# A change to a kernel

A Trainium2 kernel in raw Bass. Each change is traced through the code before it is run; then its result is given, and at the end why.

## The inputs

From the reference program:

~~~python
kernel_name = 'mk_decoder_postln_d1_seqx_r8_e7f242'
~~~

The reference program's inputs, by name, type and shape:

~~~text
x: float32 [32, 128, 128]
ctx_1024: float32 [32, 77, 128]
L0_attn_Wq: float32 [128, 128]
L0_attn_bq: float32 [128]
L0_attn_Wk: float32 [128, 128]
L0_attn_bk: float32 [128]
L0_attn_Wv: float32 [128, 128]
L0_attn_bv: float32 [128]
L0_attn_Wo: float32 [128, 128]
L0_attn_bo: float32 [128]
L0_xattn_W_Q: float32 [16, 128, 64]
L0_xattn_W_K: float32 [16, 128, 64]
L0_xattn_W_V: float32 [16, 128, 64]
L0_xattn_W_O: float32 [1024, 128]
L0_ffn_Wr: float32 [128, 8]
L0_ffn_W1: float32 [8, 128, 512]
L0_ffn_b1: float32 [8, 512]
L0_ffn_W2: float32 [8, 512, 128]
L0_ffn_b2: float32 [8, 128]
~~~

## The kernel

This version passes the check below. Parts that the changes do not touch are left out, as marked.

~~~python
from collections import namedtuple
from contextlib import ExitStack
import concourse.bass as bass
from concourse import mybir
ALU = mybir.AluOpType
ACT = mybir.ActivationFunctionType
AX = mybir.AxisListType
F32 = mybir.dt.float32
F32R = mybir.dt.float32r
BF16 = mybir.dt.bfloat16
I32 = mybir.dt.int32
P = 128
B = 32
# ... lines 14 to 20 left out
E = 8
F = 512
FC = F // P
LISTED = E - 1
DENSE = E - 1
# ... lines 26 to 30 left out
ROW = P + E
# ... lines 32 to 87 left out
TOPK = max(4, -(-2 * TOKENS // E))
# ... lines 89 to 112 left out
    bank = bank_of(at, name)
# ... lines 114 to 129 left out
def wait_apart(eng, sem, count, passed):
    wait(eng, sem, count)
    if not isinstance(count, int):
        eng.sem_inc(passed, 1)
# ... lines 134 to 143 left out
def decoder_layer(nc, x, ctx_1024, ctx_rest, WqWkWo, Wv, bqkv, bo, W_Q, W_K, W_V, W_O, Wr, W1, b1, W2, b2, out):
    ctx = ExitStack()
    with ctx:
        def sb(name, shape, dt=F32):
            return ctx.enter_context(nc.sbuf_tensor(name, shape, dt))
        def sem(name):
            return ctx.enter_context(nc.semaphore(name))
        PS = ctx.enter_context(nc.psum_tensor("PS", [P, 8, 512], F32))
# ... lines 152 to 180 left out
        b2b = sb("b2b", [P, E, P])
        wr = sb("wr", [P, E])
        b1T = sb("b1T", [P, E * FC])
# ... lines 184 to 231 left out
        logits = sb("logits", [P, B, E])
        gates = sb("gates", [P, B, E])
# ... lines 234 to 248 left out
        thr8 = sb("thr8", [E, E])
        thrb = sb("thrb", [P, E])
        before = sb("before", [P, P], BF16)
        beforef = sb("beforef", [P, P])
        onesb = sb("onesb", [P, P], BF16)
        keep = sb("keep", [P, E, 2 * B])
        taken = sb("taken", [P, E, 2, B], BF16)
        totals = sb("totals", [P, 2 * E * B])
        slot = sb("slot", [P, E, 2, B])
        slot2 = sb("slot2", [P, E, 2, B])
        sloti = sb("sloti", [P, E, B], I32)
        slotlo = sb("slotlo", [P, E, B], I32)
        slothi = sb("slothi", [P, E, B], I32)
        iota = sb("iota", [P, P], I32)
        iotab = sb("iotab", [P, B], I32)
        iotap = sb("iotap", [P, 1], I32)
        pcol = sb("pcol", [P, 1])
        hot8 = sb("hot8", [P, B, SB], BF16)
        tokens = sb("tokens", [P, 2, B, SB], BF16)
        iota8 = sb("iota8", [P, P, B // 4], BF16)
        slotlo0 = sb("slotlo0", [P, B], BF16)
        idx = sb("idx", [P, E, SB], I32)
        zeros = sb("zeros", [P, 2 * P])
        stf = sb("stf", [P, B, 6])
        mvf = sb("mvf", [P, B, 2])
        vef = sb("vef", [P, B])
        rsf = sb("rsf", [P, B])
        nmf = sb("nmf", [P, B])
        w1d = sb("w1d", [P, F])
        w2d = sb("w2d", [P, FC, P])
        weight = sb("weight", [P, B])
        self_in = sem("self_in")
        heads_in = [sem(f"heads_in{k}") for k in range(3)]
        wo_in = sem("wo_in")
        wv_in = sem("wv_in")
        small_in = sem("small_in")
        route_in = sem("route_in")
        x_in = [sem(f"x_in{k}") for k in range(2)]
        c_in = sem("c_in")
        consts = sem("consts")
        setup_full = sem("setup_full")
        setup_dve = sem("setup_dve")
        setup_act = sem("setup_act")
        full = [sem(f"ring_full{k}") for k in range(RING_BANKS)]
        free = [sem(f"ring_free{k}") for k in range(RING_BANKS)]
        ct_hi = sem("ct_hi")
        ct_lo = sem("ct_lo")
        cmain_done = sem("cmain_done")
        passed_pool = sem("passed_pool")
        cr_in = sem("cr_in")
        cr_hi = sem("cr_hi")
        cr_lo = sem("cr_lo")
        rest_out = sem("rest_out")
        rest_in = [sem(f"rest_in{k}") for k in range(2)]
        self_full = sem("self_full")
        self_free = sem("self_free")
        s2_full = sem("s2_full")
        s2_free = sem("s2_free")
        cmax_done = sem("cmax_done")
        cexp_done = sem("cexp_done")
        csum_done = sem("csum_done")
        crcp_done = sem("crcp_done")
        pn_done = sem("pn_done")
        smin_done = sem("smin_done")
        bq_done = sem("bq_done")
        sexp_done = sem("sexp_done")
        srcp_done = sem("srcp_done")
        xbo_done = sem("xbo_done")
        ln1_steps = sem("ln1_steps")
        ln2_steps = sem("ln2_steps")
        r2_done = sem("r2_done")
        var1 = sem("var1")
        rstd1 = sem("rstd1")
        var2 = sem("var2")
        rstd2 = sem("rstd2")
        x1_done = sem("x1_done")
        x2_done = sem("x2_done")
        stored = [sem(f"stored{k}") for k in range(2)]
        passed_dve = sem("passed_dve")
        passed_sp = sem("passed_sp")
        chain = sem("chain")
        attended = sem("attended")
        w1_in = sem("w1_in")
        w2_in = sem("w2_in")
        g_sub = sem("g_sub")
        g_exp = sem("g_exp")
        gates_done = sem("gates_done")
        wd_in = sem("wd_in")
        dense_full = sem("dense_full")
        dense_out = sem("dense_out")
        dense_added = sem("dense_added")
        group_done = sem("group_done")
        b2b_in = sem("b2b_in")
        columns_done = sem("columns_done")
        iota8_done = sem("iota8_done")
        gates_stored = sem("gates_stored")
        gatesT_full = sem("gatesT_full")
        counted = sem("counted")
        summed = sem("summed")
        thr8_done = sem("thr8_done")
        thrb_full = sem("thrb_full")
        taken_done = sem("taken_done")
        prefix_full = sem("prefix_full")
        onehot_done = sem("onehot_done")
        tokens_done = sem("tokens_done")
        list_full = sem("list_full")
        idx_done = sem("idx_done")
        gathered = [[sem(f"gathered{b}_{h}") for h in range(SB)] for b in range(3)]
        xeT_full = sem("xeT_full")
        xeT_done = sem("xeT_done")
        hid_full = sem("hid_full")
        hid_done = sem("hid_done")
        ye_full = sem("ye_full")
        ye_added = sem("ye_added")
        ye_done = sem("ye_done")
        cleared = sem("cleared")
        scattered = [sem(f"scattered{k}") for k in range(2)]
        fin_x = sem("fin_x")
        landed_in = [sem(f"landed_in{c}") for c in range(B // 4)]
        landed_added = sem("landed_added")
        last_by_pool = sem("last_by_pool")
        fin_var = sem("fin_var")
        fin_rstd = sem("fin_rstd")
        fin_shifted = sem("fin_shifted")
        fin_done = sem("fin_done")
        fin_pool = sem("fin_pool")
        fin_dve = sem("fin_dve")
        out_done = sem("out_done")
        table = nc.dram_tensor("table", [TOKENS, ROW], F32, kind="Internal").ap()
        spread = [nc.dram_tensor(f"spread{e}", [TOKENS, P], F32, kind="Internal").ap() for e in range(LISTED)]
        rest = nc.dram_tensor("rest", [PAIRS // PHASES, 2 * PHASES, HEADS, KEYS_REST, P], F32, kind="Internal").ap()
        rest_pairs = rest.rearrange("r (q e) (c h) k d -> (r q) (h k) e c d", e=2, c=2)
        to_clear = [t.rearrange("(q p e) d -> q p (e d)", q=PAIRS, p=P) for t in spread]
        def ring_wait_free(eng, at, name):
            wait(eng, free[bank_of(at, name)], fills_before(at, name))
        def ring_wait_full(eng, at, name):
            wait(eng, full[bank_of(at, name)], fills_before(at, name) + 1)
        def ring_wait_copied(eng, at, name):
            wait(eng, free[bank_of(at, name)], fills_before(at, name) + 1)
        HID_BANKS = (5, 6)
        def hidden_before(e):
            return FC * IN_ROUTING + 2 * FC * e + FC * sum(e > k for k in TAIL)
        TAIL = {1: IN_ROUTING, 2: IN_ROUTING + 1}
        CONSTS = 21
        SETUP = [("M", g) for g in range(4)] + [("fold", 0)] + [("N", g) for g in range(4)]
        SETUP_BANK = [0, 1, 2, 0, 1, 2, 0, 1, 2]
        FOLD = SETUP.index(("fold", 0))
        N_FIRST = FOLD + 1
        def setup_wait_copied(eng, k):
            if k in DVE_UNITS:
                eng.wait_ge(setup_dve, DVE_UNITS.index(k) + 1)
            else:
                eng.wait_ge(setup_act, ACT_UNITS.index(k) + 1)
        def setup_copy(k, copy):
            kind, g = SETUP[k]
            src = PS[:, SETUP_BANK[k], :]
            if kind == "fold":
                copy(wvo[:, :, :].rearrange("p a b -> p (a b)"), src[:, 0:2 * P], 1.0)
            else:
                hi, lo = [t.rearrange("p (b i a) d -> p b a i d", a=2, i=4)[:, g // 2, g % 2, :, :]
                          for t in (MT if kind == "M" else NN)]
                copy((hi, lo), src.rearrange("p (i d) -> p i d", d=P), CROSS_SCALE if kind == "M" else 1.0)
        ACT_UNITS = list(range(len(SETUP)))
        DVE_UNITS = [k for k, (kind, _) in enumerate(SETUP) if kind in "MN"]
        def values_pair(at):
            return (at.first + 1) % 2
        def heads_by_dve(at, h):
            return at.first == -1 and h % 8 in FIRST_HEADS_BY_DVE
        def head_copy(at, h, copy):
            name = ("A", h)
            odd = A_SLOT[(at.first // 2 * 2 + 3) % PHASES]
            if at.first % 2:
                odd = A_SLOT[(at.first + 2) % PHASES]
            src = ring[bank_of(at, name)][:, 0:4 * KEYS].rearrange("p (q e k) -> p q e k", q=2, e=2)
            dst = A.rearrange("p (s e) n -> p s e n", e=2)[:, 0:3:odd, :, h * KEYS:(h + 1) * KEYS]
            if odd == 1:
                dst = A.rearrange("p (s e) n -> p s e n", e=2)[:, 0:2, :, h * KEYS:(h + 1) * KEYS]
            copy(name, dst, src)
# ... lines 427 to 439 left out
        def _(sp):
# ... lines 441 to 522 left out
            sp.dma_start(b2b[:, :, :].rearrange("p e d -> p (e d)"),
                         b2.rearrange("(a e) d -> a (e d)", a=1).to_broadcast([P, E * P])).then_inc(b2b_in, 16)
# ... lines 525 to 553 left out
        def _(pool):
# ... lines 555 to 569 left out
            pool.iota(groupi[:, :], [[1, P]], base=0, channel_multiplier=E - 1).then_inc(consts, 1)
# ... lines 571 to 676 left out
        def _(act):
# ... lines 678 to 693 left out
            def step(at):
# ... lines 695 to 706 left out
                def logits_copy():
                    copy(at, "LG", logits[:, bass.ds(2 * (p - 1), 2), :].rearrange("p e n -> p (e n)"),
                         bank("LG")[:, 0:2 * E])
# ... lines 710 to 869 left out
        def _(dve):
# ... lines 871 to 883 left out
            dve.tensor_scalar(groupi[:, :], groupi[:, :], E - 1, None, ALU.bitwise_and).then_inc(chain, 1)
# ... lines 885 to 904 left out
            def gates_shifted(a, z):
                link(dve.tensor_reduce(gmax[:, a:z], logits[:, a:z, :], AX.X, ALU.max))
                dve.tensor_tensor(gates[:, a:z, :], logits[:, a:z, :], gmax[:, a:z].unsqueeze(2).to_broadcast([P, z - a, E]),
                                  ALU.subtract).then_inc(g_sub, 1)
            def gates_divided(a, z):
# ... lines 910 to 912 left out
                dve.tensor_tensor(gates[:, a:z, :], gates[:, a:z, :], grcp[:, a:z].unsqueeze(2).to_broadcast([P, z - a, E]),
# ... lines 914 to 1018 left out
                        copy(name, rest_half(name), ring[bank_of(at, name)][0:REST, :])
                if cross:
                    cross_sum(0)
                if runs("ahead", first):
                    wait(dve, ct_hi, nth + 2)
                    dve.tensor_tensor(cT[1][:, :], cin[:, :], cT[0][:, :].bitcast(F32),
                                      ALU.subtract).then_inc(ct_lo, 1)
                if runs("rest 1", first):
                    rest_keys(turn + 2)
                if prep:
                    self_min()
                if post:
                    second_stats(p - 1, 1, 1 - parity)
                if runs("values", first):
                    for u in VALUES_BY_DVE if first else ():
                        halves_of(at, ("VO", u), copy_half)
                if cross:
                    cross_max(1)
                if post:
                    second_norm(p - 1, 1, 1 - parity, nth - 1)
                if first == PAIRS:
                    gates_divided(0, B - 4)
                if cross:
                    cross_sub(1)
                if first == 0:
                    halves_of(at, ("VO first", 3), copy_half)
                    halves_of(at, ("VO", 1), copy_half)
                if prep:
                    first_norm()
                if cross:
                    cross_sum(1)
                if first == PAIRS - 1:
                    ring_wait_copied(dve, At(PAIRS - 2, PAIRS - 2, None, None), "LG")
                    gates_shifted(0, B - 4)
                if prep:
                    first_normed()
                if cross:
                    second_stats(p, 0, parity)
                    second_norm(p, 0, parity, nth - parity)
            attention_steps(dve, step)
            ring_wait_copied(dve, At(PAIRS, PAIRS, PAIRS // 2, None), "LG")
            gates_shifted(B - 4, B)
            gates_divided(B - 4, B)
            dve.wait_ge(gatesT_full, 1)
            link(dve.tensor_copy(gatesT[:, :], PS[:, 0, 0:2 * P]))
            columns = PS[:, 0, 2 * P:3 * P].bitcast(I32)
            dve.tensor_copy(columns, iota[:, :]).then_inc(columns_done, 1)
            for r in range(ROUNDS):
                now = pattern[:, 0, :] if r == 0 else cand[:, r % 2, :]
                for j in range(3):
                    i = dve.tensor_scalar(above[:, j, :], gatesT[:, :], now[:, j:j + 1].bitcast(F32), None,
                                          ALU.is_ge, ALU.add, accum_out=count[:, r % 2, j:j + 1])
                i.then_inc(counted, 1)
                dve.tensor_tensor(nextpat[:, :], pattern[:, r + 1, :], now[:, 3:4].to_broadcast([P, 4]),
                                  ALU.bitwise_xor)
                dve.wait_ge(summed, r + 1)
                link(dve.tensor_scalar(passed[:, :], PS[:, 0, 3 * P:3 * P + 7], float(TOPK), None, ALU.is_ge, ALU.add,
                                       accum_out=npassed[:, :]))
                link(dve.scalar_tensor_tensor(
                    out=cand[:, (r + 1) % 2, :], in0=npassed[:, :].bitcast(I32).to_broadcast([P, 4]),
                    scalar=shifts[:, r:r + 1], in1=nextpat[:, :],
                    op0=ALU.logical_shift_left if r < LEFTS else ALU.logical_shift_right, op1=ALU.bitwise_xor))
            dve.tensor_scalar(thr8[:, :], ident[0:E, 0:E], cand[0:E, ROUNDS % 2, 3:4].bitcast(F32), None,
                              ALU.mult).then_inc(thr8_done, 1)
            dve.wait_ge(thrb_full, 1)
            link(dve.tensor_copy(thrb[:, :], PS[:, 0, 3 * P + 8:3 * P + 8 + E]))
            g = gates[:, :, :].rearrange("p b e -> p e b")
            t = thrb[:, :].unsqueeze(2).to_broadcast([P, E, B])
            def take(a, z):
                dve.tensor_tensor(taken[:, a:z, 0, :], g[:, a:z, :], t[:, a:z, :], ALU.is_gt)
                dve.tensor_tensor(taken[:, a:z, 1, :], g[:, a:z, :], t[:, a:z, :], ALU.is_equal).then_inc(taken_done, 1)
            def slots(a, z):
                dve.wait_ge(prefix_full, 1 if a == 0 else 2)
                earlier, whole = [PS[:, 4, 2 * B * k:2 * B * (k + 1)] if a == 0 else PS[:, 3 + k, 2 * B * a:2 * B * z]
                                  for k in range(2)]
                flat = "p e a b -> p (e a b)"
                part = slice(2 * B * a, 2 * B * z)
                link(dve.tensor_tensor_scan(totals[:, part], keep[:, :, :].rearrange("p n b -> p (n b)")[:, part],
                                            whole, 0.0, ALU.mult, ALU.add))
                link(dve.tensor_tensor(slot2[:, a:z, :, :].rearrange(flat), earlier, totals[:, part], ALU.add))
                link(dve.scalar_tensor_tensor(out=slot[:, a:z, :, :].rearrange(flat),
                                              in0=slot2[:, a:z, :, :].rearrange(flat), scalar=-NONE,
                                              in1=taken[:, a:z, :, :].rearrange(flat), op0=ALU.add, op1=ALU.mult))
                link(dve.scalar_tensor_tensor(out=sloti[:, a:z, :], in0=slot[:, a:z, 0, :], scalar=NONE,
                                              in1=slot[:, a:z, 1, :], op0=ALU.add, op1=ALU.add))
                if a:
                    dve.tensor_scalar(slotlo[:, a:z, :], sloti[:, a:z, :], P - 1, None, ALU.bitwise_and)
                link(dve.tensor_scalar(slothi[:, a:z, :], sloti[:, a:z, :], 7, None, ALU.logical_shift_right))
                if a == 0:
                    link(dve.scalar_tensor_tensor(out=slotlo0[:, :], in0=slothi[:, 0, :], scalar=-float(P), in1=sloti[:, 0, :],
                                                  op0=ALU.mult, op1=ALU.add))
            def one_hots(e):
                if e:
                    dve.wait_ge(list_full, e)
                link(dve.tensor_tensor(hot8[:, :, :], slothi[:, e, :].unsqueeze(2).to_broadcast([P, B, SB]),
                                       iota[:, 0:SB].unsqueeze(1).to_broadcast([P, B, SB]), ALU.is_equal))
                dve.tensor_tensor(tokens[:, 0, :, :], hot8[:, :, :],
                                  iotab[:, :].unsqueeze(2).to_broadcast([P, B, SB]), ALU.mult)
                dve.tensor_scalar(tokens[:, 1, :, :], hot8[:, :, :], pcol[:, 0:1], None, ALU.mult).then_inc(tokens_done, 1)
                if e == 0:
                    dve.wait_ge(iota8_done, 1)
                for q in range(4):
                    b = B // 4 * q
                    if e == 0:
                        dve.tensor_tensor(onehot0[:, q, :, :], iota8[:, :, :],
                                          slotlo0[:, b:b + B // 4].unsqueeze(1).to_broadcast([P, P, B // 4]),
                                          ALU.is_equal).then_inc(onehot_done, 1)
                        continue
                    dve.tensor_tensor(onehot[:, b:b + B // 4, :], columns.unsqueeze(1).to_broadcast([P, B // 4, P]),
                                      slotlo[:, e, b:b + B // 4].unsqueeze(2).to_broadcast([P, B // 4, P]),
                                      ALU.is_equal).then_inc(onehot_done, 1)
            def make_idx(e):
                dve.wait_ge(list_full, e + 1)
                with nc.allow_low_precision(reason="numbers of tokens are whole and below 2 ** 24"):
                    dve.tensor_reduce(idx[:, e, :], PS[:, 7, 0:2 * SB].rearrange("p (a s) -> p s a", a=2), AX.X,
                                      ALU.add).then_inc(idx_done, 1)
            def last_results():
                e = LISTED - 1
                dve.wait_ge(scattered[e % 2], 16 * SB * (e // 2))
                for n in range(SB):
                    dve.wait_ge(ye_full, blocks_through(e, n))
                    y = y_bank(e, n // 4, n % 4)
                    dve.tensor_tensor(y, y, b2b[:, e, :], ALU.add).then_inc(ye_added, 1)
                    dve.wait_ge(ye_added, blocks_through(e, n))
                    dve.wait_ge(gathered[e % 3][n], 16 * (e // 3 + 1))
                    dve.tensor_scalar(ye[:, e % 2, n, :], y, xg[:, e % 3, n, P + e:P + e + 1], None,
                                      ALU.mult).then_inc(ye_done, 1)
            def results(e, h):
                if e >= 2:
                    dve.wait_ge(scattered[e % 2], 16 * SB * (e // 2))
                dve.wait_ge(ye_full, 2 * e + h + 1)
                y = PS[:, 1 + h, :].rearrange("p (s d) -> p s d", d=P)
                dve.tensor_tensor(y, y, b2b[:, e:e + 1, :].to_broadcast([P, 4, P]), ALU.add).then_inc(ye_added, 1)
                dve.wait_ge(ye_added, 2 * e + h + 1)
                for s in range(4 * h, 4 * h + 4):
                    dve.wait_ge(gathered[e % 3][s], 16 * (e // 3 + 1))
                dve.tensor_tensor(ye[:, e % 2, 4 * h:4 * h + 4, :], y,
                                  xg[:, e % 3, 4 * h:4 * h + 4, P + e:P + e + 1].to_broadcast([P, 4, P]),
                                  ALU.mult).then_inc(ye_done, 1)
            added = [0]
            def dense_add(g, landed_before):
                if g == 0:
                    dve.wait_ge(fin_x, 16)
                    dve.wait_ge(b2b_in, 16)
                dve.wait_ge(dense_out, g + 1)
                if landed_before:
                    dve.wait_ge(landed_added, landed_before)
                four = xall[:, 4 * g:4 * g + 4, :]
                link(dve.tensor_tensor(four, four, b2b[:, DENSE:DENSE + 1, :].to_broadcast([P, 4, P]), ALU.add))
                for b in range(4 * g, 4 * g + 4):
                    i = dve.scalar_tensor_tensor(out=fin[:, b, :], in0=xall[:, b, :], scalar=weight[:, b:b + 1],
                                                 in1=fin[:, b, :], op0=ALU.mult, op1=ALU.add)
                i.then_inc(dense_added, 1)
                added[0] += 1
            def add_landed(e, first, last):
                if e == 0 and first == 0:
                    dve.wait_ge(fin_x, 16)
                if added[0]:
                    dve.wait_ge(dense_added, added[0])
                for c in range(first, last):
                    dve.wait_ge(landed_in[c], 16 * (e + 1))
                    if e:
                        dve.wait_ge(landed_added, B // 4 * (e - 1) + c + 1)
                    dve.tensor_tensor(fin[:, 4 * c:4 * c + 4, :], fin[:, 4 * c:4 * c + 4, :],
                                      landed[:, 4 * c:4 * c + 4, :], ALU.add).then_inc(landed_added, 1)
            take(0, 1)
            slots(0, 1)
# ... lines 1186 to 1197 stand in the diff
                results(e, 0)
                if e + 3 < LISTED:
                    make_idx(e + 3)
                if e >= 2:
                    add_landed(e - 2, 0, B // 8)
                results(e, 1)
                if e >= 2:
                    add_landed(e - 2, B // 8, B // 4)
                if e < 2:
                    for k in range(IN_ROUTING // 2 * e, IN_ROUTING // 2 * (e + 1)):
                        dense_add(k, 0)
                if e - 1 in TAIL:
                    dense_add(TAIL[e - 1], B // 4 * (e - 1))
            add_landed(LISTED - 3, 0, B // 4)
            last_results()
            add_landed(LISTED - 2, 0, B // 4)
            def fin_shift(c):
                dve.wait_ge(fin_rstd, c + 1)
                dve.scalar_tensor_tensor(out=nmf[:, 4 * c:4 * c + 4],
                                         in0=mvf[:, 4 * c:4 * c + 4, 0:1].rearrange("p b a -> p (b a)"), scalar=-1.0,
                                         in1=rsf[:, 4 * c:4 * c + 4], op0=ALU.mult, op1=ALU.mult).then_inc(fin_shifted, 1)
            dve.wait_ge(landed_added, B // 4 * (LISTED - 1))
            for c in range(B // 4):
                if c in LAST_BY_POOL:
                    dve.wait_ge(last_by_pool, LAST_BY_POOL.index(c) + 1)
                else:
                    dve.wait_ge(landed_in[c], 16 * LISTED)
                    link(dve.tensor_tensor(fin[:, 4 * c:4 * c + 4, :], fin[:, 4 * c:4 * c + 4, :],
                                           landed[:, 4 * c:4 * c + 4, :], ALU.add))
                for b in range(4 * c, 4 * c + 4):
                    i = dve.bn_stats(stf[:, b, :], fin[:, b, :])
                link(i)
                for b in range(4 * c, 4 * c + 4):
                    i = dve.bn_aggr(mvf[:, b, :], stf[:, b, :])
                link(i)
                dve.tensor_scalar(vef[:, 4 * c:4 * c + 4], mvf[:, 4 * c:4 * c + 4, 1:2].rearrange("p b a -> p (b a)"), EPS,
                                  None, ALU.add).then_inc(fin_var, 1)
                if c:
                    fin_shift(c - 1)
            fin_shift(B // 4 - 1)
            for b in (B - 2, B - 1):
                i = dve.tensor_scalar(fin[:, b, :], fin[:, b, :], mvf[:, b, 0:1], rsf[:, b:b + 1],
                                      ALU.subtract, ALU.mult)
            i.then_inc(fin_dve, 1)
        @block.tensor
        def _(pe):
            pe.wait_ge(consts, 2)
            def keep_warm(n, bank=7):
                for _ in range(n):
                    pe.matmul(PS[:, bank, 0:P], ones[:, :], ones[:, :], start=True, stop=True)
            keep_warm(WARM)
            pe.wait_ge(consts, 4)
            def set_up_unit(k):
                kind, g = SETUP[k]
                for earlier in range(k - 1, -1, -1):
                    if SETUP_BANK[earlier] == SETUP_BANK[k]:
                        setup_wait_copied(pe, earlier)
                        break
                bank = PS[:, SETUP_BANK[k], :]
                if kind == "fold":
                    pe.wait_ge(small_in, 16 * 2)
                    pe.wait_ge(wv_in, 16)
                    pe.matmul(bank[:, 0:P], wv[:, :], wT[:, 2, :], start=True, stop=True)
                    pe.matmul(bank[:, P:2 * P], bcol[:, 2:3].to_broadcast([P, P]), wT[:, 2, :], start=True, stop=False)
                    i = pe.matmul(bank[:, P:2 * P], ones[0:1, :], brow[0:1, 0:P], start=False, stop=True)
                else:
                    if g == 0:
                        for w in ((0, 1) if kind == "M" else (2,)):
                            pe.wait_ge(heads_in[w], 16)
                        if kind == "N":
                            pe.wait_ge(wo_in, 16)
                    lo = DK * (g % 2)
                    for j in range(4):
                        c = 4 * (g // 2) + j
                        lhsT = wheadsT[lo:lo + DK, 1 if kind == "M" else 2, c, :]
                        rhs = wheadsT[lo:lo + DK, 0, c, :] if kind == "M" else won[lo:lo + DK, c, :]
                        i = pe.matmul(bank[:, j * P:(j + 1) * P], lhsT, rhs, start=True, stop=True)
                i.then_inc(setup_full, 1)
            def step(at):
                p, first, nth, turn = at
# ... lines 1278 to 1330 left out
                def router():
                    bank = unit("LG")
                    ring_wait_copied(pe, at, "x2T")
                    for e in range(2):
                        i = pe.matmul(bank[:, e * E:(e + 1) * E], x2T[:, e, :], wr[:, :], start=True, stop=True)
# ... lines 1336 to 1446 left out
                    done(i, "x2T")
                if prep and cross:
                    self_values()
                if ahead:
                    heads(mine[3:6])
                if cross:
                    keep_warm(LAST_WARM[2] if alone else 0)
                    cross_out(0, parity)
                if runs("rest 1", first):
                    wait(pe, cr_lo, turn + 2)
                    rest_values(("rest", 0))
                    rest_values(("rest", 1))
                if runs("rest 2", first):
                    rest_values(("rest", 2))
                    rest_values(("rest", 3))
                if ahead:
                    heads(mine[6:8])
                if runs("values", first):
                    values(("VO", 2))
                if prep:
                    x1_transposes()
                if runs("values", first):
                    values(("VO", 3))
                if post:
                    router()
            attention_steps(pe, step)
            for k in range(RING_BANKS):
                n = sum(runs(stage, q) for q in range(-2, PAIRS + 1) for j, (_, stage) in enumerate(UNITS[q % PHASES])
                        if j % RING_BANKS == k)
                pe.wait_ge(free[k], n)
            def dense_hidden(k, g, h, c):
                if k >= len(HID_BANKS):
                    pe.wait_ge(hid_done, k - len(HID_BANKS) + 1)
                pe.matmul(PS[:, HID_BANKS[k % len(HID_BANKS)], :], w1d[:, c * P:(c + 1) * P],
                          xall[:, 4 * g:4 * g + 4, :].rearrange("p b t -> p (b t)"), start=True, stop=True).then_inc(hid_full, 1)
            def dense_result(k, g, h, s):
                if s == 0:
                    pe.wait_ge(hid_done, k)
                    if g >= 2:
                        pe.wait_ge(dense_out, g - 1)
                for c in range(FC):
                    i = pe.matmul(PS[:, 1 + h, s * P:(s + 1) * P], hid[:, c, 512 * h + s * P:512 * h + (s + 1) * P],
                                  w2d[:, c, :], start=(c == 0), stop=(c == FC - 1))
                if s == 3:
                    i.then_inc(dense_full, 1)
            done_so_far = [0]
            def dense(n):
                for k in range(done_so_far[0], done_so_far[0] + n):
                    g, j = divmod(k - FC, 2 * FC)
                    if k < FC:
                        dense_hidden(k, 0, 0, k)
                    elif g == IN_ROUTING - 1:
                        dense_result(FC * (g + 1), g, g % 2, j)
                    elif j % 2 == 0:
                        dense_hidden(FC * (g + 1) + j // 2, g + 1, (g + 1) % 2, j // 2)
                    else:
                        dense_result(FC * (g + 1), g, g % 2, j // 2)
                done_so_far[0] += n
            pe.wait_ge(consts, CONSTS)
            pe.wait_ge(gates_done, 2)
            for g in range(2):
                i = pe.transpose(PS[:, 0, g * P:(g + 1) * P],
                                 gates[:, B // 2 * g:B // 2 * (g + 1), :].rearrange("p b e -> p (b e)"), ident[:, :])
            i.then_inc(gatesT_full, 1)
            pe.wait_ge(wd_in, 16 * 2)
            dense(2)
            pe.wait_ge(group_done, 1)
            pe.wait_ge(columns_done, 1)
            for r in range(ROUNDS):
                pe.wait_ge(counted, r + 1)
                pe.matmul(PS[:, 0, 3 * P:3 * P + 7], group[:, :], count[:, r % 2, :], start=True, stop=True).then_inc(summed, 1)
                if r < ROUNDS - 1:
                    dense(2)
            pe.wait_ge(thr8_done, 1)
            pe.matmul(PS[:, 0, 3 * P + 8:3 * P + 8 + E], ones[0:E, :], thr8[:, :], start=True, stop=True).then_inc(thrb_full, 1)
            def prefix(a, z):
                pe.wait_ge(taken_done, 1 if a == 0 else 2)
                t = taken[:, a:z, :, :].rearrange("p e a b -> p (e a b)")
                earlier, whole = [PS[:, 4, 2 * B * k:2 * B * (k + 1)] if a == 0 else PS[:, 3 + k, 2 * B * a:2 * B * z]
                                  for k in range(2)]
# ... lines 1527 to 1533 stand in the diff
                    pe.wait_ge(idx_done, e)
                for b in range(B):
                    if b % (B // 4) == 0:
                        pe.wait_ge(onehot_done, 4 * e + b // (B // 4) + 1)
# ... lines 1538 to 1544 stand in the diff
                if e:
                    pe.wait_ge(xeT_done, 2 * (e - 1) + h + 1)
                for s in range(4):
                    pe.wait_ge(gathered[e % 3][4 * h + s], 16 * (e // 3 + 1))
                    i = pe.transpose(PS[:, 3 + h, s * P:(s + 1) * P], xg[:, e % 3, 4 * h + s, 0:P], ident[:, :])
                i.then_inc(xeT_full, 1)
            def hidden(e, h):
                pe.wait_ge(xeT_done, 2 * e + h + 1)
                for c in range(FC):
                    k = hidden_before(e) + FC * h + c
                    pe.wait_ge(hid_done, k - len(HID_BANKS) + 1)
                    pe.matmul(PS[:, HID_BANKS[k % len(HID_BANKS)], :], w1[:, e, c * P:(c + 1) * P], xeT[:, 512 * h:512 * h + 512],
                              start=True, stop=True).then_inc(hid_full, 1)
            def second_layer(e, h):
                if e < LISTED - 1:
                    pe.wait_ge(hid_done, hidden_before(e) + FC * (h + 1))
                if e == LISTED - 1:
                    pe.wait_ge(ye_done, 2 * e)
                elif e:
                    pe.wait_ge(ye_done, 2 * (e - 1) + h + 1)
                if e == 0:
                    pe.wait_ge(dense_out, IN_ROUTING - 1 + h)
                if e - 1 in TAIL and h:
                    pe.wait_ge(dense_out, TAIL[e - 1] + 1)
                for s in range(4):
                    if e == LISTED - 1 and h:
                        pe.wait_ge(ye_done, blocks_through(e, s))
                    if e == LISTED - 1 and s == 2:
                        pe.wait_ge(xeT_done, 2 * (e + 1))
                    for c in range(FC):
                        if e == LISTED - 1 and s == 0:
                            pe.wait_ge(hid_done, hidden_before(e) + FC * h + c + 1)
                        i = pe.matmul(y_bank(e, h, s), hid[:, c, (4 * h + s) * P:(4 * h + s + 1) * P],
                                      w2[:, e, c, :], start=(c == 0), stop=(c == FC - 1))
                    if e == LISTED - 1:
                        i.then_inc(ye_full, 1)
                if e < LISTED - 1:
# ... lines 1582 to 1588 stand in the diff
            pe.wait_ge(w2_in, 16)
            transpose_rows(0, 0)
            for e in range(LISTED):
                hidden(e, 0)
                if e == 0:
                    transpose_rows(0, 1)
                    make_list(2)
                if e - 1 in TAIL:
                    pe.wait_ge(ye_done, 2 * e)
                    for s in range(4):
                        dense_result(hidden_before(e), TAIL[e - 1], 1, s)
                if e < LISTED - 1:
                    hidden(e, 1)
                    second_layer(e, 0)
                else:
                    transpose_rows(e, 1)
                    second_layer(e, 0)
                    hidden(e, 1)
                if e + 1 < LISTED:
                    transpose_rows(e + 1, 0)
                if e + 1 < LISTED - 1:
                    transpose_rows(e + 1, 1)
                if e + 3 < LISTED:
                    make_list(e + 3)
                second_layer(e, 1)
                if e in TAIL:
                    for c in range(FC):
                        dense_hidden(hidden_before(e) + 2 * FC + c, TAIL[e], 1, c)
def laid_out(inputs):
    import numpy as _np
    a = {name: _np.asarray(value) for name, value in inputs.items()}
    x = a["x"].reshape(PAIRS, 2, P, P)
    heads = {name: a[f"L0_xattn_{name}"].reshape(HEADS // 2, 2, P, DK).transpose(1, 3, 0, 2).reshape(P, HEADS // 2, P)
             for name in ("W_Q", "W_K", "W_V")}
    return {
        "x": _np.stack([x.transpose(0, 2, 1, 3), x.transpose(0, 3, 1, 2)], axis=2),
        "ctx_1024": a["ctx_1024"].reshape(B // 4, 4, KEYS, P).transpose(0, 3, 1, 2).reshape(B // 4, P, 4 * KEYS),
        "ctx_rest": a["ctx_1024"][:, KEYS_MAIN:, :].reshape(PAIRS // PHASES, 2 * PHASES, KEYS_REST, P).transpose(
            0, 3, 1, 2).reshape(PAIRS // PHASES, P, REST),
        "WqWkWo": _np.stack([a["L0_attn_Wq"].T, a["L0_attn_Wk"].T, a["L0_attn_Wo"].T], axis=1),
        "Wv": a["L0_attn_Wv"],
        "bqkv": _np.stack([a["L0_attn_bq"], a["L0_attn_bk"], a["L0_attn_bv"]], axis=1),
        "bo": a["L0_attn_bo"],
        "W_Q": heads["W_Q"],
        "W_K": heads["W_K"],
        "W_V": heads["W_V"],
        "W_O": a["L0_xattn_W_O"].reshape(HEADS // 2, P, P).transpose(1, 0, 2),
        "Wr": a["L0_ffn_Wr"],
        "W1": a["L0_ffn_W1"].transpose(1, 0, 2),
        "b1": a["L0_ffn_b1"].reshape(E * FC, P).T,
        "W2": a["L0_ffn_W2"].reshape(E, FC, P, P).transpose(2, 0, 1, 3),
        "b2": a["L0_ffn_b2"],
    }
def kernel(**inputs):
    import numpy as _np
    import concourse.bacc as _bacc
    from concourse import mybir as _mybir
    from concourse.bass_utils import run_bass_kernel_spmd as _run
    nc = _bacc.Bacc("TRN2", target_bir_lowering=False, num_devices=1)
    arrays, args = {}, []
    for name, value in laid_out(inputs).items():
        a = _np.ascontiguousarray(value)
        arrays[f"in_{name}"] = a
        args.append(nc.dram_tensor(f"in_{name}", a.shape, _mybir.dt.from_np(a.dtype), kind="ExternalInput").ap())
    args.append(nc.dram_tensor("out_x", (P, B, P), F32, kind="ExternalOutput").ap())
    decoder_layer(nc, *args)
    r = _run(nc, [arrays], core_ids=[0])
    return _np.ascontiguousarray(r.results[0]["out_x"].transpose(1, 0, 2))
~~~

## The check

Each version is built for the chip and then run in the instruction-level simulator with its race detector on. The run must end, and the outputs must be finite and agree with the reference within bounds. A version can fail by a data race, a semaphore race, a deadlock, NaN or inf, wrong values, a read of memory that it has not written, or a refusal by the build. The simulator fills memory that was never written with NaN and refuses most reads of bytes that still belong to an earlier tile.

## Change 1, to the kernel above

~~~diff
--- before.py
+++ after.py
@@ -1186,12 +1186,14 @@
             one_hots(0)
             take(1, E)
             make_idx(0)
-            slots(1, E)
+            slots(1, 2)
+            one_hots(1)
+            make_idx(1)
+            slots(2, E)
             link(dve.scalar_tensor_tensor(out=weight[:, :], in0=sloti[:, DENSE, :], scalar=float(TOPK),
                                           in1=g[:, DENSE, :], op0=ALU.is_lt, op1=ALU.mult))
-            for e in range(1, 3):
-                one_hots(e)
-                make_idx(e)
+            one_hots(2)
+            make_idx(2)
             for e in range(LISTED - 1):
                 if e + 3 < LISTED:
                     one_hots(e + 3)
@@ -1527,7 +1529,7 @@
                 pe.matmul(earlier, before[:, :], t, start=True, stop=True)
                 pe.matmul(whole, onesb[:, :], t, start=True, stop=True).then_inc(prefix_full, 1)
             prefix(0, 1)
-            dense(4)
+            dense(2)
             def make_list(e):
                 pe.wait_ge(tokens_done, e + 1)
                 if e:
@@ -1538,7 +1540,7 @@
                     one = onehot[:, b, :] if e else onehot0[:, b // (B // 4), :, b % (B // 4)]
                     i = pe.matmul(PS[:, 7, 0:2 * SB], one, tokens[:, :, b, :],
                                   start=(b == 0), stop=(b == B - 1))
-                    if e < 2 and b in (B // 4 - 1, 3 * B // 4 - 1):
+                    if e == 1 and b in (B // 4 - 1, 3 * B // 4 - 1):
                         dense(1)
                 i.then_inc(list_full, 1)
             def transpose_rows(e, h):
@@ -1582,7 +1584,7 @@
                     i.then_inc(ye_full, 1)
             make_list(0)
             prefix(1, E)
-            dense(7)
+            dense(8)
             make_list(1)
             dense(FC * 2 * IN_ROUTING - done_so_far[0])
             pe.wait_ge(w1_in, 16)
~~~

### Trace

1. The hunks, in order.
   - DVE: `slots(1, E)` splits into `slots(1, 2)` and `slots(2, E)`, with `one_hots(1)` and `make_idx(1)` moved between them. `weight` and `one_hots(2)`, `make_idx(2)` follow. This touches PSUM banks 3, 4, 7 and 0, slot*, hot8, tokens, onehot, idx, and prefix_full, list_full, tokens_done, onehot_done, idx_done.
   - PE: `dense(4)` becomes `dense(2)` after `prefix(0, 1)`.
   - PE: the `dense(1)` inside `make_list` now runs only for e == 1.
   - PE: `dense(7)` becomes `dense(8)` after `prefix(1, E)`. Dense work touches banks 1, 2, 5, 6, hid_full, hid_done, dense_full, dense_out.

2. Dense counts. `done_so_far` carries the unit number, and the last call is `dense(FC * 2 * IN_ROUTING - done_so_far[0])`, so the total is unchanged. Up to make_list(1) the old order issued 4 + 2 + 7 = 13 units after the rounds, and the new one issues 2 + 0 + 8 = 10; the final call takes 3 more. Unit order, bank `k % 2` and hid_full order are the same. The two units inside make_list(1) write banks other than 7, so the accumulation group in bank 7 keeps its bits: the Trainium skill (PSUM) gives a start matmul a zero region of only its own bank. This closes for values.

3. Can the new DVE order block?
   - DVE does `take(1, E)` (taken_done 2), then make_idx(0) waits list_full 1.
   - PE make_list(0) needs tokens_done 1 and onehot_done 1 to 4, all issued before by one_hots(0). Then prefix(1, E) needs taken_done 2, already issued, and raises prefix_full to 2.
   - DVE slots(1, 2) waits prefix_full 2. one_hots(1) waits list_full 1 and raises tokens_done to 2 and onehot_done to 8.
   - PE make_list(1) waits idx_done 1, tokens_done 2, onehot_done 5 to 8, and raises list_full to 2; make_idx(1) passes.
   - slots(2, E) waits prefix_full 2, already reached.
   - one_hots(2) waits list_full 2.

   No cycle appears in printed lines; the ACT side of hid_done is left out, but its unit order is unchanged.

4. Slices in the split. For (1, 2), `part` is 64:128; earlier is `PS[:, 3, 64:128]` and whole is `PS[:, 4, 64:128]`. For (2, 8), `part` is 128:512 in both banks. Does the scan change when cut? It runs `totals = keep * state + whole` from 0.0. The contents of keep are left out; its shape [P, E, 2 * B] is one run per expert, and slots(0, 1) already starts an expert afresh, so a cut on an expert edge is consistent. sloti and slothi for expert 1 are linked before hot8 reads them. slotlo for expert 1 precedes the linked slothi on the same engine, and one_hots(1) has several linked or waited instructions before its first onehot. `weight` reads sloti[:, 7, :], written in slots(2, E) before it and linked. These close.

5. Buffers reused by one_hots(1). hot8 and tokens are rewritten after list_full 1, when make_list(0) has finished reading them. `columns` in bank 0 was written before the rounds, and PE's last bank 0 write is the thrb matmul, which DVE awaited with thrb_full. This is closed by those waits.

6. Banks 3 and 4 after the split. PE writes them in prefix(1, E). Who writes them next? `transpose_rows(e, h)` does `pe.transpose(PS[:, 3 + h, s * P:(s + 1) * P], ...)`: for (0, 0) it covers bank 3, columns 0 to 511, and for (0, 1) bank 4, columns 0 to 511. Is each ordered after DVE's reads by slots?
   - Previously, PE's make_list(1) waited onehot_done 5 to 8. Those came from one_hots(1), behind the whole of slots(1, E) with its links. So the wait in make_list(1) ordered every read of banks 3 and 4 before transpose_rows(0, 0).
   - Now onehot_done 5 to 8 comes after slots(1, 2) only. The reads of bank 3 and 4 columns 128:512 in slots(2, E) come after make_idx(1), which itself waits for PE's list_full 2.

7. Does another PE wait between make_list(1) and transpose_rows(0, 0) cover slots(2, E)?
   - `dense(FC * 2 * IN_ROUTING - done_so_far[0])` waits on hid_done and dense_out. No printed DVE line raises either.
   - `pe.wait_ge(w1_in, 16)` and `pe.wait_ge(w2_in, 16)` are weight loads.
   - transpose_rows(0, 0) has `if e: pe.wait_ge(xeT_done, ...)`, which is skipped for e = 0, then `pe.wait_ge(gathered[0][s], 16)` for s = 0 to 3. A gather of expert 0 needs idx[:, 0, :], that is idx_done 1, raised by make_idx(0) before slots(1, 2). The Pool lines are left out, but nothing in expert 0's gather consumes slots(2, E).

   So no printed wait orders the bank 3 write after the `earlier` read `PS[:, 3, 128:512]`.

8. Bank 4 likewise. hidden(0, 0) waits xeT_done 1, which no printed DVE line raises, and then transpose_rows(0, 1) waits gathered[0][4..7]. The first PE wait that follows slots(2, E) on DVE is in make_list(2): tokens_done 3 and onehot_done 9. That stands after both transposes in PE's stream. The scan's `whole` read of bank 4 is therefore also uncovered.

9. Could time alone separate them? The remaining dense units and the weight waits probably leave DVE microseconds to finish slots(2, E). That is a likely timing and not an order: a slow DVE could still be reading bank 3 when PE writes it. The Trainium skill (PSUM) says engines on one bank and quadrant must be guarded by semaphore, and that a collision is a hardware error, not a stall. The suspicion stays open, and it concerns the same bytes as well as the same bank.

10. Remaining accesses. make_list(2) writes bank 7 after `pe.wait_ge(idx_done, 2)`, raised by make_idx(1), so bank 7 is covered. make_idx(1) reads bank 7 before that write. Dense results in banks 1 and 2 do not meet DVE until results(0, 0), after ye_full. No new operand shape is unusual: [P, 6, 2, 32] in place of [P, 7, 2, 32].

11. Weighing. Values, semaphore counts and progress hold. The one fault is the lost order between DVE's slots(2, E) reads of banks 3 and 4 and PE's transposes of expert 0; make_list(1) formerly supplied it through onehot_done. A detector that goes by semaphore order should report it as a data race; an unseen Pool or ACT wait that covers it is the remaining doubt.

Verdict before the run: it fails with a data race (chance of passing: 17 in 100).

### Result

The version failed with a data race.

~~~text
PsumBankConflict: PSUM bank conflict (core 0): PE WRITE(PS) and the earlier DVE READ(PS) both use PSUM bank 3, partitions 0-31, and nothing orders them: the earlier instruction is DVE instruction #682 and engine PE is only synchronized with DVE instructions through #679.
Prior Instruction I-3282 : DVE TensorTensor wait:S[chain]>=54 out=[dt.float32@slot2_set+128:[[512, 128], [1, 384]]] in=[dt.float32@PS_set+1664:[[4096, 128], [1, 384]], dt.float32@totals_set+128:[[512, 128], [1, 384]]] op=AluOpType.add  update:S[chain]++1
Current Instruction I-5566 :  PE Matmult wait:S[gathered0_0]>=16 out=[dt.float32@PS_set+1536:[[4096, 128], [1, 128]]] in=[dt.float32@ident_set:[[128, 128], [1, 128]], dt.float32@shared1_set:[[3264, 128], [1, 128]]] start_tensor_calc=True stop_tensor_calc=True is_transpose=True tile_size=(128, 128) tile_position=(0, 0) 
~~~

## Trying a fix

Steps 6 and 7 found this. DVE #682, `PS_set+1664`, is the `earlier` read of bank 3, columns 128:512, in `slots(2, E)`; PE's `PS_set+1536` is the first transpose, columns 0:128: same bank, disjoint bytes. PE knows DVE through #679. One wait before `transpose_rows(0, 0)` also covers bank 4.

~~~diff
--- before.py
+++ after.py
@@ -1590,4 +1590,5 @@
             pe.wait_ge(w1_in, 16)
             pe.wait_ge(w2_in, 16)
+            pe.wait_ge(tokens_done, 3)
             transpose_rows(0, 0)
             for e in range(LISTED):
~~~

`tokens_done` reaches 3 in `one_hots(2)`, behind the linked reads of `slots(2, E)`, so both banks are covered. `one_hots(2)` needs only `list_full` 2, which PE raises in `make_list(1)` before the new wait, so no cycle arises. A fourth increment needs `list_full` 3, which comes after the wait, so the count is safe. The remaining risk is a left-out Pool or ACT line that relied on the old order. Chance of passing: 88 in 100.

The patched version passed the check.

The run confirms that the wait on `tokens_done` gives the missing order in the simulator; the patched version was not run on a chip. It cures the fault with somewhat more order than needed: beyond the two reads, expert 0's transposes also wait for the rest of `slots(2, E)`, for `weight`, and for `hot8` and the token products of `one_hots(2)`. In the first kernel they already waited for all of these except the work of `one_hots(2)`. Bank 4's part was not tested alone. That the reads are "linked" rests on the left-out body of `link`.

## Why change 1 failed

The rule that any two engines on one bank and quadrant must be ordered comes from the Trainium skill's page on PSUM, and the check applies it even at disjoint columns. In the first kernel, the counts of onehot_done that `make_list(1)` awaits were raised behind the whole of `slots(1, E)` and protected both banks; after the change they are raised before `slots(2, E)`. That page reports PSUM_COLLISION and wrong data for overlapping accesses even at disjoint columns, so on a chip (not run) that error and a wrong read are to be expected if the two overlap in time.

The trace in hindsight. The forecast was right. Step 6 decided it, and step 7 found no wait in place of the lost one. Step 9's "it concerns the same bytes as well as the same bank" holds for the call as a whole, since s = 1 to 3 write the read columns; the reported pair alone, s = 0, is disjoint. Step 9's "microseconds" was a guess. Steps 4 and 5 each name one tensor wrongly, without effect on the verdict: `hot8` is made from `slothi` and does not read `sloti`, and `make_list(0)` reads `tokens` but not `hot8`. Step 7 rested on left-out Pool lines for the gather; the result settles that no unseen wait covers the reported read. Bank 4 in step 8 was not reported; in the patched version the count that step 8 names, tokens_done 3, is awaited before both transposes of expert 0.

To carry over. When one block of PSUM reads is split and a producer step moves between the halves, check whether a later semaphore count had been ordering all the reads before another engine's next access to the same bank and quadrant, even at other columns.
